# Node-block table loads, transpose and product order, and the split of the final normalisation between engines

A Trainium2 kernel in raw Bass, reviewed for correctness before it was run.

## The reference

~~~python
import numpy as np
import jax
import jax.numpy as jnp
def _softmax(x, axis=-1):
    return jax.nn.softmax(x, axis=axis)
def _gelu(x):
    return jax.nn.gelu(x, approximate=True)
def _silu(x):
    return jax.nn.silu(x)
def _sigmoid(x):
    return jax.nn.sigmoid(x)
def _layernorm(x, axis=-1, eps=1e-05):
    m = jnp.mean(x, axis=axis, keepdims=True)
    v = jnp.var(x, axis=axis, keepdims=True)
    return (x - m) / jnp.sqrt(v + eps)
def _scatter_add(tgt, idx, src, axis=0):
    return tgt.at[idx].add(src)
def _segment_sum(src, seg, n):
    return jax.ops.segment_sum(src, seg, n)
kernel_name = 'mk_gnn_resnorm_d2_gnn_r32_b10e23'
def setup_inputs(seed: int=0):
    np.random.seed(seed)
    _w = jnp.asarray
    def _rec_inputs():
        import jax
        import jax.numpy as jnp
        _gk = jax.random.key(seed)
        x = -0.0002117 + 1 * jax.random.normal(jax.random.fold_in(_gk, 1), (3125, 256), jnp.float32)
        src = jax.random.randint(jax.random.fold_in(_gk, 2), (50000,), 0, 3125, jnp.int32)
        dst = jnp.minimum((3125 * jax.random.uniform(jax.random.fold_in(_gk, 3), (50000,)) ** 2.0).astype(jnp.int32), 99999)
        _o = jnp.argsort(dst, stable=True)
        src = src[_o]
        dst = dst[_o]
        edge_attr_64 = 0.000102155 + 1.00015 * jax.random.normal(jax.random.fold_in(_gk, 12), (50000, 64), jnp.float32)
        edge_weight = jax.random.uniform(jax.random.fold_in(_gk, 14), (50000,), jnp.float32, 0.0, 1)
        return (x, src, dst, edge_attr_64, edge_weight)
    x, src, dst, edge_attr_64, edge_weight = _rec_inputs()
    def _L0_gnn_setup():
        import jax, jax.numpy as jnp
        import numpy as np
        N_NODES = 3125
        N_EDGES = 100000
        D_IN = 256
        UNITS = 256
        key = jax.random.key(seed)
        k1, k2, k3, k4, k5 = jax.random.split(key, 5)
        x = jax.random.normal(k1, (N_NODES, D_IN), dtype=jnp.float32)
        edge_row = jax.random.randint(k2, (N_EDGES,), 0, N_NODES, dtype=jnp.int64)
        edge_col = jax.random.randint(k3, (N_EDGES,), 0, N_NODES, dtype=jnp.int64)
        edge_val = jax.random.uniform(k4, (N_EDGES,), dtype=jnp.float32)
        kernel = jax.random.normal(k5, (D_IN, UNITS), dtype=jnp.float32) * (1.0 / np.sqrt(D_IN))
        bias = jnp.zeros((UNITS,), dtype=jnp.float32)
        return {'x': x, 'edge_row': edge_row, 'edge_col': edge_col, 'edge_val': edge_val, 'kernel': kernel, 'bias': bias}
    _L0_gnn_all = _L0_gnn_setup()
    _L0_gnn_in = {k: v for k, v in _L0_gnn_all.items() if k in ('kernel', 'bias')}
    del _L0_gnn_all
    def _L1_gnn_setup():
        import jax, jax.numpy as jnp
        import numpy as np
        N_NODES = 50000
        N_EDGES = 15625
        HDIM = 256
        EDIM = 64
        MSG_H = 512
        UPD_H = 512
        LN_EPS = 1e-05
        def _mlp(x, W1, b1, W2, b2):
            return jax.nn.relu(x @ W1 + b1) @ W2 + b2
        def _layer_norm(x, gamma, beta):
            mu = jnp.mean(x, axis=-1, keepdims=True)
            var = jnp.mean(jnp.square(x - mu), axis=-1, keepdims=True)
            return (x - mu) * jax.lax.rsqrt(var + LN_EPS) * gamma + beta
        key = jax.random.key(seed)
        ks = jax.random.split(key, 12)
        def lin_init(k, fan_in, fan_out):
            bound = 1.0 / np.sqrt(fan_in)
            return jax.random.uniform(k, (fan_in, fan_out), jnp.float32, -bound, bound)
        h = jax.random.normal(ks[0], (N_NODES, HDIM), jnp.float32)
        edge_index = jax.random.randint(ks[1], (2, N_EDGES), 0, N_NODES, jnp.int64)
        edge_attr = jax.random.normal(ks[2], (N_EDGES, EDIM), jnp.float32)
        eW1 = lin_init(ks[3], 2 * HDIM + EDIM, MSG_H)
        eb1 = jnp.zeros((MSG_H,), jnp.float32)
        eW2 = lin_init(ks[4], MSG_H, HDIM)
        eb2 = jnp.zeros((HDIM,), jnp.float32)
        nW1 = lin_init(ks[5], 2 * HDIM, UPD_H)
        nb1 = jnp.zeros((UPD_H,), jnp.float32)
        nW2 = lin_init(ks[6], UPD_H, HDIM)
        nb2 = jnp.zeros((HDIM,), jnp.float32)
        ln_gamma = jnp.ones((HDIM,), jnp.float32)
        ln_beta = jnp.zeros((HDIM,), jnp.float32)
        return {'h': h, 'edge_index': edge_index, 'edge_attr': edge_attr, 'eW1': eW1, 'eb1': eb1, 'eW2': eW2, 'eb2': eb2, 'nW1': nW1, 'nb1': nb1, 'nW2': nW2, 'nb2': nb2, 'ln_gamma': ln_gamma, 'ln_beta': ln_beta}
    _L1_gnn_all = _L1_gnn_setup()
    _L1_gnn_in = {k: v for k, v in _L1_gnn_all.items() if k in ('eW1', 'eb1', 'eW2', 'eb2', 'nW1', 'nb1', 'nW2', 'nb2', 'ln_gamma', 'ln_beta')}
    del _L1_gnn_all
    return {'x': x, 'src': src, 'dst': dst, 'edge_attr_64': edge_attr_64, 'edge_weight': edge_weight, 'L0_gnn_kernel': _L0_gnn_in['kernel'], 'L0_gnn_bias': _L0_gnn_in['bias'], 'L1_gnn_eW1': _L1_gnn_in['eW1'], 'L1_gnn_eb1': _L1_gnn_in['eb1'], 'L1_gnn_eW2': _L1_gnn_in['eW2'], 'L1_gnn_eb2': _L1_gnn_in['eb2'], 'L1_gnn_nW1': _L1_gnn_in['nW1'], 'L1_gnn_nb1': _L1_gnn_in['nb1'], 'L1_gnn_nW2': _L1_gnn_in['nW2'], 'L1_gnn_nb2': _L1_gnn_in['nb2'], 'L1_gnn_ln_gamma': _L1_gnn_in['ln_gamma'], 'L1_gnn_ln_beta': _L1_gnn_in['ln_beta']}
def reference(x, src, dst, edge_attr_64, edge_weight, L0_gnn_kernel, L0_gnn_bias, L1_gnn_eW1, L1_gnn_eb1, L1_gnn_eW2, L1_gnn_eb2, L1_gnn_nW1, L1_gnn_nb1, L1_gnn_nW2, L1_gnn_nb2, L1_gnn_ln_gamma, L1_gnn_ln_beta):
    import jax
    import jax.numpy as jnp
    def _L0_gnn_ref(x, edge_row, edge_col, edge_val, kernel, bias):
        import jax, jax.numpy as jnp
        import numpy as np
        N_NODES = 3125
        N_EDGES = 100000
        D_IN = 256
        UNITS = 256
        gathered = edge_val[:, None] * x[edge_col]
        agg = jax.ops.segment_sum(gathered, edge_row, num_segments=N_NODES)
        out = jnp.matmul(agg, kernel) + bias
        return jax.nn.relu(out)
    def _L1_gnn_ref(h, edge_index, edge_attr, eW1, eb1, eW2, eb2, nW1, nb1, nW2, nb2, ln_gamma, ln_beta):
        import jax, jax.numpy as jnp
        import numpy as np
        N_NODES = 50000
        N_EDGES = 15625
        HDIM = 256
        EDIM = 64
        MSG_H = 512
        UPD_H = 512
        LN_EPS = 1e-05
        def _mlp(x, W1, b1, W2, b2):
            return jax.nn.relu(x @ W1 + b1) @ W2 + b2
        def _layer_norm(x, gamma, beta):
            mu = jnp.mean(x, axis=-1, keepdims=True)
            var = jnp.mean(jnp.square(x - mu), axis=-1, keepdims=True)
            return (x - mu) * jax.lax.rsqrt(var + LN_EPS) * gamma + beta
        src = edge_index[0]
        dst = edge_index[1]
        m_in = jnp.concatenate([h[src], h[dst], edge_attr], axis=1)
        m = _mlp(m_in, eW1, eb1, eW2, eb2)
        agg = jax.ops.segment_sum(m, dst, num_segments=h.shape[0])
        h_upd = _mlp(jnp.concatenate([h, agg], axis=1), nW1, nb1, nW2, nb2)
        return _layer_norm(h + h_upd, ln_gamma, ln_beta)
    edge_index = jnp.stack([src, dst])
    x = _layernorm(x + _L0_gnn_ref(x, src, dst, edge_weight, L0_gnn_kernel, L0_gnn_bias), axis=-1)
    x = _layernorm(x + _L1_gnn_ref(x, edge_index, edge_attr_64, L1_gnn_eW1, L1_gnn_eb1, L1_gnn_eW2, L1_gnn_eb2, L1_gnn_nW1, L1_gnn_nb1, L1_gnn_nW2, L1_gnn_nb2, L1_gnn_ln_gamma, L1_gnn_ln_beta), axis=-1)
    return x
_drawn_inputs = setup_inputs
def setup_inputs(seed=0):
    import zlib
    import numpy as np
    out = dict(_drawn_inputs(seed))
    spreads = {'L0_gnn_bias': (0.0, 0.1),
     'L1_gnn_eb1': (0.0, 0.1),
     'L1_gnn_eb2': (0.0, 0.1),
     'L1_gnn_nb1': (0.0, 0.449),
     'L1_gnn_nb2': (0.0, 0.1),
     'L1_gnn_ln_gamma': (1.0, 0.2),
     'L1_gnn_ln_beta': (0.0, 0.1)}
    factors = {'edge_attr_64': 2.801}
    for name, (base, spread) in spreads.items():
        noise = np.random.default_rng([zlib.crc32(name.encode()), seed]).standard_normal(out[name].shape)
        drawn = base * np.exp(spread * noise) if base else spread * noise
        out[name] = jnp.asarray(drawn.astype(out[name].dtype))
    for name, factor in factors.items():
        out[name] = (out[name] * factor).astype(out[name].dtype)
    return out
~~~

## The kernel before

This version passed the check below.

Parts that the change does not touch are left out, as marked.

~~~python
from contextlib import ExitStack
import concourse.bass as bass
from concourse import mybir
F32 = mybir.dt.float32
BF16 = mybir.dt.bfloat16
I32 = mybir.dt.int32
ALU = mybir.AluOpType
ACT = mybir.ActivationFunctionType
AX = mybir.AxisListType
P = 128
W = 64
TPI = 8
HT = TPI // 2
GPI = TPI // 2
TABLES = 4
D = 256
HID = 512
EA = 64
BPI = 5
NPI = BPI * P
EPS = 1e-5
FAR = 1 << 20
def build(nc, a, out, n_nodes, n_tiles):
    NG = n_tiles // 2
    NB = -(-n_nodes // NPI) * BPI
    NP = NB * P
    NK = NP // W
    NW = -(-n_nodes // W)
    TR = NP + P
    CP = NG // 2
    NI = NB // BPI
    xk_d = nc.dram_tensor("xk_scratch", (NP, D), F32, kind="Internal").ap()
    table = [nc.dram_tensor(f"table{r}_scratch", (TR, D), F32, kind="Internal").ap() for r in range(TABLES)]
    A_d = nc.dram_tensor("A_scratch", (NP, HID), F32, kind="Internal").ap()
    B_d = nc.dram_tensor("B_scratch", (NP, HID), F32, kind="Internal").ap()
    hn_d = nc.dram_tensor("h_scratch", (NP, D), F32, kind="Internal").ap()
    hT_d = nc.dram_tensor("hT_scratch", (D, NP), F32, kind="Internal").ap()
    deg_d = nc.dram_tensor("deg_scratch", (1, NP), F32, kind="Internal").ap()
# ... lines 39 to 41 left out
    with ctx:
        def sb(c, name, shape, dt=F32):
            return c.enter_context(nc.sbuf_tensor(name, shape, dt))
        def pb(c, name, shape, dt=F32):
            return c.enter_context(nc.psum_tensor(name, shape, dt))
        def sem(name):
            return ctx.enter_context(nc.semaphore(name))
        def sems(name, n):
            return [sem(f"{name}{i}") for i in range(n)]
        def over_tiles(eng, body):
            body(0, True, False)
            with eng.Fori(1, n_tiles // TPI - 1) as i:
                body(eng.snap(i * TPI), False, False)
            body(n_tiles - TPI, False, True)
        def ahead(work, t, g, start, end):
            if g < GPI:
                work(t, g, start)
            elif not end:
                work(t + TPI, g - GPI, False)
        def over_blocks(eng, body):
            body(0, True, False)
            with eng.Fori(1, NI - 1) as i:
                body(i, False, False)
            body(NI - 1, False, True)
        turn = sem("turn")
        def gate(eng):
            eng.sem_inc(turn, 1)
        def before(k, per, slots):
            q = k - 1
            while (q % per) % slots != k % slots:
                q -= 1
            return q + 1
        iota = sb(ctx, "iota", [P, W])
        iota64 = sb(ctx, "iota64", [P, W])
        pid = sb(ctx, "pid", [P, 1])
        pmod = sb(ctx, "pmod", [P, 1])
# ... lines 78 to 91 left out
        S = sb(ctx, "S", [P, NK, HID])
# ... lines 93 to 130 left out
        with st:
# ... lines 132 to 160 left out
            with nc.Block() as block:
                @block.sync
                def _(sp):
                    xT = a["xT"].rearrange("(c p) n -> p c n", p=P)
                    def body(i, start, end):
                        for s in range(BPI):
                            if not start:
                                sp.wait_ge(s_xmm, i * BPI + (s + 1 - BPI))
                            sp.dma_start(xt[:, s, :, :], xT[:, :, bass.ds(i * NPI + s * P, P)]).then_inc(s_xt[s], 16)
                    sp.dma_start(kw[:, :, :], a["K"].rearrange("(c p) n -> p c n", p=P)).then_inc(s_kw, 16)
                    sp.dma_start(chk[:, :, :], a["dst_row"].rearrange("o (p g e) -> (o p) g e", g=2, e=2 * P)).then_inc(s_chk, 16)
                    sp.dma_start(first_i[:, :], a["dst_row"][:, 0:n_tiles * P:2 * P], allow_slow_non_contiguous=True).then_inc(s_first, 16)
                    sp.dma_start(dci[:, :], a["dst_col"]).then_inc(s_dst, 16)
                    sp.dma_start(sci[:, :], a["src_col"]).then_inc(s_src, 16)
                    sp.dma_start(w_c[:, :], a["w_col"]).then_inc(s_w, 16)
                    over_blocks(sp, body)
                    sp.dma_start(wa[:, :, :], a["eW1"][0:D, :].rearrange("(c p) n -> p c n", p=P)).then_inc(n_w, 16)
                    sp.dma_start(wb[:, :, :], a["eW1"][D:2 * D, :].rearrange("(c p) n -> p c n", p=P)).then_inc(n_w, 16)
                    sp.dma_start(eb1[:, :], a["eb1"].broadcast_to([P, HID])).then_inc(n_w, 16)
                    sp.dma_start(nw1[:, :, :], a["nW1"].rearrange("(c p) n -> p c n", p=P)).then_inc(f_w, 16)
# ... lines 181 to 183 left out
                    sp.dma_start(nb1[:, :], a["nb1_col"]).then_inc(f_w, 16)
                    sp.dma_start(gam[:, :], a["gamma"].broadcast_to([P, D])).then_inc(f_gb, 16)
                    sp.dma_start(bet[:, :], a["beta"].broadcast_to([P, D])).then_inc(f_gb, 16)
                    sp.dma_start(nb2[:, :], a["nb2"].broadcast_to([P, D])).then_inc(f_gb, 16)
                    sp.wait_ge(s_w, 16)
                @block.scalar
# ... lines 190 to 313 left out
        def neighbour_sum(first_pass):
            st = ExitStack()
            with st:
# ... lines 317 to 337 left out
                NTAB = 6
                with nc.Block() as block:
# ... lines 340 to 360 left out
                    def _(dve):
# ... lines 362 to 368 left out
                        def body(t, start, end):
                            for hh in range(2):
# ... lines 371 to 394 left out
                                if not start:
                                    for j in range(HT * hh, HT * hh + HT):
                                        dve.wait_ge(c_add[j], t * 2)
                                dve.tensor_tensor(idx[:, js], jump[:, js], src_c[:, cols], ALU.add).then_inc(c_idx, HT)
                        def jumps(t, hh):
                            return t // HT + (NTAB + hh + 1)
                        over_tiles(dve, body)
                        if first_pass:
                            dve.wait_ge(c_count, n_tiles + 1)
                            dve.tensor_copy(degc[:, :], ps_d[0:W, 0:NK]).then_inc(c_deg, 1)
                            dve.wait_ge(c_degt, 1)
                            dve.tensor_copy(degr[:, :], ps_t[0:NK, 0:W]).then_inc(c_deg, 1)
                    @block.tensor
                    def _(pe):
# ... lines 409 to 411 left out
                        def body(t, start, end):
                            for hh in range(2):
                                if not start:
                                    pe.wait_ge(c_pickc, t + HT * hh + HT - TPI)
                                for j in range(HT * hh, HT * hh + HT):
                                    pe.wait_ge(c_hot, t + j + 1)
                                    pe.matmul(ps_p[:, hh, (j % HT) * P:(j % HT + 1) * P], whot[:, j, :], same[:, j, :],
                                              start=True, stop=True).then_inc(c_pick, 1)
                                if first_pass:
                                    pe.wait_ge(c_digit, t + HT * hh + HT)
                                    for j in range(HT * hh, HT * hh + HT):
                                        mm = pe.matmul(ps_d[0:W, 0:NK], lohot[:, j, :], hihot[:, j, :], start=False, stop=False)
                                    mm.then_inc(c_count, HT)
                                pe.wait_ge(c_pickc, t + HT * hh + HT)
                                for j in range(HT * hh, HT * hh + HT):
# ... lines 427 to 430 left out
                                    pe.matmul(ps_m[:, j // 2, (j % 2) * D:(j % 2 + 1) * D], pick[:, j, :], win[:, j // 2, :],
                                              start=True, stop=True).then_inc(c_msg, 1)
                        over_tiles(pe, body)
                        if first_pass:
                            pe.matmul(ps_d[0:W, 0:NK], none[:, :], none[:, 0:NK], start=False, stop=True).then_inc(c_count, 1)
                            pe.wait_ge(c_deg, 1)
                            pe.transpose(ps_t[0:NK, 0:W], degc[:, :], ident[0:W, 0:W]).then_inc(c_degt, 1)
                    @block.scalar
                    def _(act):
# ... lines 440 to 455 left out
                    def _(pool):
                        def body(t, start, end):
                            for j in range(TPI):
# ... lines 459 to 462 left out
                                if j >= TABLES:
                                    pool.wait_ge(c_add[j - TABLES], t * 2 + 16)
                                elif not start:
                                    pool.wait_ge(c_add[j - TABLES + TPI], t * 2)
                                gate(pool)
                                pool.indirect_dma_start(table[j % TABLES][:, :], bass.IndirectOffsetOnAxis(ap=idx[:, j:j + 1], axis=0),
                                                        msg[:, j, :], None, compute_op=ALU.add).then_inc(c_add[j], 16)
                        pool.memset(win[W:P, :, :], 0.0).then_inc(c_zero, 1)
                        over_tiles(pool, body)
# ... lines 472 to 510 left out
        with st:
# ... lines 512 to 518 left out
            vare = sb(st, "vare", [P, BPI])
            rstd = sb(st, "rstd", [P, BPI])
            h = sb(st, "h", [P, BPI, D])
            hT = sb(st, "hT", [P, BPI, 2, P])
            ao = sb(st, "ao", [P, BPI, HID])
            bo = sb(st, "bo", [P, BPI, HID])
            ps_t = pb(st, "ps_th", [P, 2, 512])
            ps_ab = pb(st, "ps_ab", [P, 4, HID])
            with nc.Block() as block:
                @block.gpsimd
                def _(pool):
                    pool.memset(half[:, :], -0.5).then_inc(n_half, 1)
                    def load(i):
                        for r in range(TABLES):
                            pool.dma_start(part[:, r, :, :], table[r][bass.ds(i * NPI, NPI), :].rearrange("(s p) c -> p s c", p=P)).then_inc(n_in, 16)
                        pool.dma_start(xin[:, :, :], a["x"][bass.ds(i * NPI, NPI), :].rearrange("(s p) c -> p s c", p=P)).then_inc(n_in, 16)
                    def root(i):
                        pool.wait_ge(n_var, i + 1)
                        if not isinstance(i, int) or i:
                            pool.wait_ge(n_h, i * BPI)
                        pool.tensor_tensor(rstd[:, :], vare[:, :], half[:, :], ALU.pow).then_inc(n_rs, 1)
                    load(0)
                    pool.wait_ge(n_half, 1)
                    root(0)
                    pool.wait_ge(n_w, 48)
                    def body(i, start, end):
                        if not end:
                            load(i + 1)
                        for s in range(BPI):
                            if s == 3 and not end:
                                root(i + 1)
                            pool.wait_ge(n_abc, i * (2 * BPI) + (2 * s + 2))
                            pool.tensor_tensor(bo[:, s, :], bo[:, s, :], eb1[:, :], ALU.add).then_inc(n_b, 1)
                    over_blocks(pool, body)
                @block.vector
                def _(dve):
                    def body(i, start, end):
                        dve.wait_ge(n_in, i * (16 * (TABLES + 1)) + 16 * (TABLES + 1))
                        if not start:
                            dve.wait_ge(n_h, i * BPI)
                        dve.tensor_tensor(pair0[:, :, :], part[:, 0, :, :], part[:, 1, :, :], ALU.add)
                        dve.tensor_tensor(part[:, 2, :, :], part[:, 2, :, :], part[:, 3, :, :], ALU.add).then_inc(n_sum, 1)
                        dve.wait_ge(n_sum, i * 5 + 1)
                        dve.tensor_tensor(pair0[:, :, :], pair0[:, :, :], part[:, 2, :, :], ALU.add).then_inc(n_sum, 1)
                        dve.wait_ge(n_sum, i * 5 + 2)
                        dve.scalar_tensor_tensor(pre[:, :, :], pair0[:, :, :], 0.0, xin[:, :, :], ALU.max, ALU.add).then_inc(n_sum, 1)
                        dve.wait_ge(n_sum, i * 5 + 3)
                        for s in range(BPI):
                            ins = dve.bn_stats(stats[:, s, :], pre[:, s, :])
                        ins.then_inc(n_sum, 1)
                        dve.wait_ge(n_sum, i * 5 + 4)
                        gate(dve)
                        for s in range(BPI):
                            ins = dve.bn_aggr(mv[:, s, :], stats[:, s, :])
                        ins.then_inc(n_sum, 1)
                        dve.wait_ge(n_sum, i * 5 + 5)
                        dve.tensor_scalar(vare[:, :], mv[:, :, 1], EPS, None, ALU.add).then_inc(n_var, 1)
                        dve.wait_ge(n_rs, i + 1)
                        for s in range(BPI):
                            if not start:
                                dve.wait_ge(n_t, i * BPI + (s + 1 - BPI))
                                dve.wait_ge(n_st[s], i * 64)
                            dve.tensor_scalar(h[:, s, :], pre[:, s, :], mv[:, s, 0:1], rstd[:, s:s + 1], ALU.subtract,
                                              ALU.mult).then_inc(n_h, 1)
                    over_blocks(dve, body)
                @block.tensor
                def _(pe):
                    pe.wait_ge(n_w, 48)
                    def body(i, start, end):
                        for s in range(BPI):
                            pe.wait_ge(n_h, i * BPI + (s + 1))
                            if not start or s >= 2:
                                pe.wait_ge(n_tc, i * BPI + before(s, BPI, 2))
                            for c in range(2):
                                mm = pe.transpose(ps_t[:, s % 2, c * P:(c + 1) * P], h[:, s, c * P:(c + 1) * P], ident[:, :])
                            mm.then_inc(n_t, 1)
                            pe.wait_ge(n_tc, i * BPI + (s + 1))
                            for z, w in enumerate((wa, wb)):
                                slot = (2 * s + z) % 4
                                if not start or s >= 2:
                                    pe.wait_ge(n_abc, i * (2 * BPI) + before(2 * s + z, 2 * BPI, 4))
                                for c in range(2):
                                    mm = pe.matmul(ps_ab[:, slot, :], hT[:, s, c, :], w[:, c, :], start=c == 0, stop=c == 1)
                                mm.then_inc(n_ab, 1)
                    over_blocks(pe, body)
                @block.scalar
                def _(act):
                    def body(i, start, end):
                        for s in range(BPI):
                            act.wait_ge(n_t, i * BPI + (s + 1))
                            if not start:
                                act.wait_ge(n_ab, i * (2 * BPI) + (2 * s + 2 - 2 * BPI))
                                act.wait_ge(n_st[s], i * 64)
                            act.copy(hT[:, s, :, :], ps_t[:, s % 2, 0:2 * P].rearrange("p (c n) -> p c n", c=2)).then_inc(n_tc, 1)
                            for z in range(2):
                                act.wait_ge(n_ab, i * (2 * BPI) + (2 * s + z + 1))
                                act.copy((bo if z else ao)[:, s, :], ps_ab[:, (2 * s + z) % 4, :]).then_inc(n_abc, 1)
                    over_blocks(act, body)
                @block.sync
                def _(sp):
                    hT_v = hT_d.rearrange("(c p) n -> p c n", p=P)
                    def body(i, start, end):
                        for s in range(BPI):
                            rows = bass.ds(i * NPI + s * P, P)
                            sp.wait_ge(n_tc, i * BPI + (s + 1))
                            sp.dma_start(hT_v[:, :, rows], hT[:, s, :, :]).then_inc(n_st[s], 16)
                            sp.wait_ge(n_h, i * BPI + (s + 1))
                            sp.dma_start(hn_d[rows, :], h[:, s, :]).then_inc(n_st[s], 16)
                            sp.wait_ge(n_abc, i * (2 * BPI) + (2 * s + 1))
                            sp.dma_start(A_d[rows, :], ao[:, s, :]).then_inc(n_st[s], 16)
                            sp.wait_ge(n_b, i * BPI + (s + 1))
                            sp.dma_start(B_d[rows, :], bo[:, s, :]).then_inc(n_st[s], 16)
                    over_blocks(sp, body)
                    for s in range(BPI):
                        sp.wait_ge(n_st[s], 64 * NI)
        node_weights.close()
        m_tab = sem("m_tab")
        m_wc = sem("m_wc")
        m_ea = sems("m_ea", 2)
        m_drow = sems("m_drow", 2)
        m_idx = sem("m_idx")
        m_win = sems("m_win", GPI)
        m_gat = sems("m_gat", TPI)
        m_row = sem("m_row")
        m_hot = sem("m_hot")
# ... lines 644 to 649 left out
        def message_sum(first_pass):
            st = ExitStack()
            with st:
# ... lines 653 to 669 left out
                with nc.Block() as block:
# ... lines 671 to 693 left out
                    def _(pool):
                        def body(t, start, end):
                            for j in range(TPI):
# ... lines 697 to 700 left out
                                pool.indirect_dma_start(pre[:, j, :], None, A_d[:, :],
                                                        bass.IndirectOffsetOnAxis(ap=gidx[:, j:j + 1], axis=0),
                                                        compute_op=ALU.add).then_inc(m_gat[j], 16)
                        over_tiles(pool, body)
                    @block.vector
                    def _(dve):
# ... lines 707 to 724 left out
                        def pick_hots(t, g, start):
# ... lines 726 to 729 left out
                            dve.tensor_scalar(lhs[0:W, 2 * g:2 * g + 2, :], drow[:, 2 * g:2 * g + 2, :],
                                              winid[0:W, bass.ds(t // 2 + g, 1)], None, ALU.is_equal).then_inc(m_hot, 2)
                        def sum_hots(t, g, start):
                            if not start:
                                dve.wait_ge(m_agg, t + 2 * g + 2 - TPI)
                            dve.scalar_tensor_tensor(wrow[:, g, :], iota[:, :], res[:, bass.ds(t // 2 + g, 1)], iota64[:, :],
                                                     ALU.is_lt, ALU.add).then_inc(m_row, 1)
                            dve.wait_ge(m_row, t // 2 + (g + 1))
                            for j in (2 * g, 2 * g + 1):
                                dve.tensor_scalar(hot[:, j, :], wrow[:, g, :], rel[:, bass.ds(t + j, 1)], None,
                                                  ALU.is_equal).then_inc(m_hots, 1)
                        def to_s(at, t, g, start):
# ... lines 742 to 745 left out
                            dve.scalar_tensor_tensor(S[:, bass.ds(at, 1), :], ps_a[:, g:g + 1, :], above[:, grp],
                                                     S[:, bass.ds(at, 1), :], ALU.mult, ALU.add).then_inc(m_out, 1)
                            dve.scalar_tensor_tensor(S[:, bass.ds(at + 1, 1), :], ps_a[:, g:g + 1, :], below[:, grp],
                                                     S[:, bass.ds(at + 1, 1), :], ALU.mult, ALU.add).then_inc(m_out, 1)
                        for g in range(GPI):
                            pick_hots(0, g, True)
# ... lines 752 to 765 left out
                    def _(act):
                        def copies(t, g, start):
                            for j in (2 * g, 2 * g + 1):
                                act.wait_ge(m_pre, t + j + 1)
                                if not start:
                                    act.wait_ge(m_relu, t + j + 1 - TPI)
                                act.copy(pre[:, j, :], ps_p[:, j % HT, :]).then_inc(m_copy, 1)
                        def relus(t, g, start):
                            for j in (2 * g, 2 * g + 1):
# ... lines 775 to 778 left out
                        def indices(t, g):
                            act.copy(gidx[:, 2 * g:2 * g + 2], src_c[:, bass.ds(t + 2 * g, 2)]).then_inc(m_idx, 2)
                        for g in range(GPI):
                            indices(0, g)
# ... lines 783 to 791 left out
                    def _(pe):
                        pe.wait_ge(m_wc, 16 * GPI)
                        def products(t, g, start):
                            if g % 2 == 0:
                                pe.wait_ge(m_ea[g // 2], t * 2 + 16)
                            pe.wait_ge(m_win[g], t * 2 + 16)
                            pe.wait_ge(m_hot, t + 2 * g + 2)
                            for j in (2 * g, 2 * g + 1):
                                if not start or j >= HT:
                                    pe.wait_ge(m_copy, t + j + 1 - HT)
                                pe.matmul(ps_p[:, j % HT, :], lhs[:, j, :], rhs[:, g, :], start=True, stop=True).then_inc(m_pre, 1)
                        def sums(t, g, start):
                            if not start:
                                pe.wait_ge(m_out, t + 2 * g + 2 - TPI)
                            pe.wait_ge(m_hots, t + 2 * g + 2)
                            for j in (2 * g, 2 * g + 1):
                                pe.wait_ge(m_relu, t + j + 1)
                                q = W * (j % 2)
                                pe.matmul(ps_a[q:q + W, g, :], hot[:, j, :], hid[:, j, :], start=True, stop=True).then_inc(m_agg, 1)
                        for g in range(GPI):
                            products(0, g, True)
# ... lines 813 to 825 left out
        f_tc = sem("f_tc")
        f_ts = sem("f_ts")
        f_g4 = sem("f_g4")
        f_a = sem("f_a")
        f_z = sem("f_z")
        f_u = sem("f_u")
        f_o = sem("f_o")
        f_y = sem("f_y")
        f_seq = sem("f_seq")
        f_var = sem("f_var")
        f_rs = sem("f_rs")
        f_n = sem("f_n")
        f_g = sem("f_g")
        f_out = sem("f_out")
        f_st = sem("f_st")
        NV = NPI // 2
        KV = NV // W
        st = ExitStack()
        with st:
            half = sb(st, "half2", [P, BPI])
            sst = sb(st, "sst", [P, 2 * KV, HID])
            hT = sb(st, "hT2", [P, 2, NPI])
            deg = sb(st, "deg2", [P, NPI])
            aT = sb(st, "aT", [P, 2, NPI])
            hin = sb(st, "hin", [P, BPI, D])
# ... lines 851 to 862 left out
            with nc.Block() as block:
                @block.sync
                def _(sp):
                    hT_v = hT_d.rearrange("(c p) n -> p c n", p=P)
                    def body(i, start, end):
                        if not start:
                            sp.wait_ge(f_t, i * 8)
                        sp.dma_start(sst[:, :, :], S[:, bass.ds(i * (2 * KV), 2 * KV), :]).then_inc(f_s, 16)
                        if not start:
                            sp.wait_ge(f_z, i * 8)
                            gate(sp)
                            sp.wait_ge(f_a, i * 4)
                        sp.dma_start(hT[:, :, :], hT_v[:, :, bass.ds(i * NPI, NPI)]).then_inc(f_h, 16)
                        sp.dma_start(deg[:, :], deg_d[:, bass.ds(i * NPI, NPI)].broadcast_to([P, NPI])).then_inc(f_h, 16)
                        if not start:
                            sp.wait_ge(f_y, i * BPI)
                        sp.dma_start(hin[:, :, :], hn_d[bass.ds(i * NPI, NPI), :].rearrange("(s p) c -> p s c", p=P)).then_inc(f_hin, 16)
                    over_blocks(sp, body)
                @block.tensor
                def _(pe):
                    pe.wait_ge(f_w, 80)
                    def body(i, start, end):
                        pe.wait_ge(f_s, i * 16 + 16)
                        for v in range(2):
                            for c in range(4):
                                if not start or v or c >= 2:
                                    pe.wait_ge(f_ts, i * 8 + (4 * v + c - 1))
                                for k in range(KV):
                                    mm = pe.transpose(ps_s[:, c % 2, k * P:(k + 1) * P],
                                                      sst[:, KV * v + k, c * P:(c + 1) * P], ident[:, :])
                                mm.then_inc(f_t, 1)
                        for v in range(2):
                            pe.wait_ge(f_ts, i * 8 + (4 * v + 4))
                            for f in range(2):
# ... lines 897 to 900 left out
                                for c in range(4):
                                    mm = pe.matmul(ps_z[:, f, 0:NV], w2[:, c, f * P:(f + 1) * P], sT[:, v, c, :],
                                                   start=c == 0, stop=c == 3)
                                mm.then_inc(f_g4, 1)
                        pe.wait_ge(f_h, i * 32 + 32)
                        for v in range(2):
                            for m in range(4):
# ... lines 908 to 913 left out
                                for c in range(4):
                                    src = hT if c < 2 else aT
                                    mm = pe.matmul(ps_z[:, m % 2, 0:NV], nw1[:, c, m * P:(m + 1) * P],
                                                   src[:, c % 2, v * NV:(v + 1) * NV], start=c == 0, stop=c == 3)
                                mm.then_inc(f_z, 1)
                        for s in range(BPI):
                            pe.wait_ge(f_u, i * 8 + (8 if (s + 1) * P > NV else 4))
                            if not start or s >= 2:
                                pe.wait_ge(f_y, i * BPI + before(s, BPI, 2))
                            for m in range(4):
                                mm = pe.matmul(ps_o[:, s % 2, 0:D], uT[:, m, s * P:(s + 1) * P], nw2[:, m, :],
                                               start=m == 0, stop=m == 3)
                            mm.then_inc(f_o, 1)
                    over_blocks(pe, body)
                @block.scalar
# ... lines 929 to 936 left out
                                act.copy(sT[:, v, c, :].rearrange("p (k n) -> p k n", n=W),
                                         ps_s[:, c % 2, 0:KV * P].rearrange("p (k n) -> p k n", n=P)[:, :, 0:W]).then_inc(f_tc, 1)
                        for v in range(2):
                            for m in range(4):
                                act.wait_ge(f_z, i * 8 + (4 * v + m + 1))
                                if not start:
                                    act.wait_ge(f_o, i * BPI)
                                act.activation(uT[:, m, v * NV:(v + 1) * NV], ps_z[:, m % 2, 0:NV], ACT.Relu,
                                               bias=nb1[:, m:m + 1]).then_inc(f_u, 1)
                    over_blocks(act, body)
                @block.vector
                def _(dve):
                    def norm(i, q, src):
                        for s in range(BPI):
                            ins = dve.bn_stats(stats[:, s, :], src[:, s, :])
                        ins.then_inc(f_seq, 1)
                        dve.wait_ge(f_seq, i * 4 + (2 * q + 1))
                        gate(dve)
                        for s in range(BPI):
                            ins = dve.bn_aggr(mv[:, s, :], stats[:, s, :])
                        ins.then_inc(f_seq, 1)
                        dve.wait_ge(f_seq, i * 4 + (2 * q + 2))
                        dve.tensor_scalar(vare[:, :], mv[:, :, 1], EPS, None, ALU.add).then_inc(f_var, 1)
                        dve.wait_ge(f_rs, i * 2 + (q + 1))
                    def norms(i):
                        dve.wait_ge(f_y, i * BPI + BPI)
                        norm(i, 0, y)
                        for s in range(BPI):
                            ins = dve.tensor_scalar(y2[:, s, :], y[:, s, :], mv[:, s, 0:1], rstd[:, s:s + 1], ALU.subtract, ALU.mult)
                        ins.then_inc(f_n, 1)
                        dve.wait_ge(f_g, i * 2 + 2)
                        norm(i, 1, y)
                        for s in range(BPI):
                            ins = dve.tensor_scalar(y2[:, s, :], y[:, s, :], mv[:, s, 0:1], rstd[:, s:s + 1], ALU.subtract, ALU.mult)
                        ins.then_inc(f_out, 1)
                    def body(i, start, end):
                        for v in range(2):
                            for c in range(4):
                                dve.wait_ge(f_tc, i * 8 + (4 * v + c + 1))
                                half_t = sT[:, v, c, :].rearrange("p (k n) -> p k n", n=W)
                                dve.tensor_tensor(half_t, ps_s[:, c % 2, 0:KV * P].rearrange("p (k n) -> p k n", n=P)[:, :, W:P],
                                                  half_t, ALU.add).then_inc(f_ts, 1)
                        dve.wait_ge(f_h, i * 32 + 32)
                        if not start:
                            dve.wait_ge(f_z, i * 8)
                        for v in range(2):
                            for f in range(2):
                                dve.wait_ge(f_g4, i * 4 + (2 * v + f + 1))
                                dve.scalar_tensor_tensor(aT[:, f, v * NV:(v + 1) * NV], deg[:, v * NV:(v + 1) * NV], eb2[:, f:f + 1],
                                                         ps_z[:, f, 0:NV], ALU.mult, ALU.add).then_inc(f_a, 1)
                        if not start:
                            norms(i - 1)
                            dve.wait_ge(f_out, i)
                        dve.wait_ge(f_hb, i * 2 + 2)
                        for s in range(BPI):
                            dve.wait_ge(f_o, i * BPI + (s + 1))
                            dve.tensor_tensor(y[:, s, :], ps_o[:, s % 2, 0:D], hin[:, s, :], ALU.add).then_inc(f_y, 1)
                    over_blocks(dve, body)
                    norms(NI - 1)
                @block.gpsimd
                def _(pool):
                    pool.memset(half[:, :], -0.5).then_inc(f_half, 1)
                    pool.wait_ge(f_half, 1)
                    pool.wait_ge(f_gb, 48)
                    def row(v):
                        return v[:, None, :].broadcast_to([P, BPI, D])
                    def norms(i, end):
                        pool.wait_ge(f_var, i * 2 + 1)
                        pool.tensor_tensor(rstd[:, :], vare[:, :], half[:, :], ALU.pow).then_inc(f_rs, 1)
                        pool.wait_ge(f_n, i + 1)
                        pool.tensor_tensor(y2[:, :, :], y2[:, :, :], row(gam), ALU.mult).then_inc(f_g, 1)
                        pool.wait_ge(f_g, i * 2 + 1)
                        pool.tensor_tensor(y[:, :, :], y2[:, :, :], hbeta[:, :, :], ALU.add).then_inc(f_g, 1)
                        pool.wait_ge(f_var, i * 2 + 2)
                        pool.tensor_tensor(rstd[:, :], vare[:, :], half[:, :], ALU.pow).then_inc(f_rs, 1)
                        pool.wait_ge(f_out, i + 1)
                        if not end:
                            pool.dma_start(out[bass.ds(i * NPI, NPI), :].rearrange("(s p) c -> p s c", p=P), y2[:, :, :]).then_inc(f_st, 16)
                        else:
                            left = n_nodes - (NI - 1) * NPI
                            whole = left // P
                            at = (NI - 1) * NPI
                            stores = 0
                            if whole:
                                pool.dma_start(out[at:at + whole * P, :].rearrange("(s p) c -> p s c", p=P), y2[:, 0:whole, :]).then_inc(f_st, 16)
                                stores += 1
                            if left % P:
                                pool.dma_start(out[at + whole * P:n_nodes, :], y2[0:left % P, whole, :]).then_inc(f_st, 16)
                                stores += 1
                            pool.wait_ge(f_st, 16 * (NI - 1 + stores))
                    def body(i, start, end):
                        if not start:
                            norms(i - 1, False)
                        pool.wait_ge(f_hin, i * 16 + 16)
                        pool.tensor_tensor(hbeta[:, :, :], hin[:, :, :], row(bet), ALU.add).then_inc(f_hb, 1)
                        pool.wait_ge(f_hb, i * 2 + 1)
                        pool.tensor_tensor(hin[:, :, :], hin[:, :, :], row(nb2), ALU.add).then_inc(f_hb, 1)
                        if not start:
                            pool.wait_ge(f_st, i * 16)
                    over_blocks(pool, body)
                    norms(NI - 1, True)
def kernel(x, src, dst, edge_attr_64, edge_weight, L0_gnn_kernel, L0_gnn_bias, L1_gnn_eW1, L1_gnn_eb1, L1_gnn_eW2,
           L1_gnn_eb2, L1_gnn_nW1, L1_gnn_nb1, L1_gnn_nW2, L1_gnn_nb2, L1_gnn_ln_gamma, L1_gnn_ln_beta):
    import numpy as np
    import concourse.bacc as bacc
    from concourse.bass_utils import run_bass_kernel_spmd
    nodes, edges = x.shape[0], src.shape[0]
    tiles = -(-edges // (TPI * P)) * TPI
    pad = tiles * P - edges
    NP = -(-nodes // NPI) * NPI
    x = np.concatenate([np.asarray(x), np.zeros((NP - nodes, D), np.float32)])
# ... lines 1048 to 1075 left out
    aps = {n: nc.dram_tensor(f"in_{n}", v.shape, mybir.dt.from_np(v.dtype), kind="ExternalInput").ap() for n, v in ins.items()}
    out = nc.dram_tensor("out", (nodes, D), F32, kind="ExternalOutput").ap()
# ... lines 1078 to 1080 left out
~~~

## The change

The change takes work off the GpSimd queue and shortens dependency chains in the two node phases. Table and `x` loads move to the sync queue and are prefetched a block ahead. TensorE and ScalarE do the transpose for row block `s + 1` before the products and copies of block `s`. In the last phase the gamma multiply and the `hbeta` add are folded into two `scalar_tensor_tensor` passes on VectorE, so GpSimd only computes `rstd`, prepares `hin` and `hbeta`, and stores.

~~~diff
--- before.py
+++ after.py
@@ -57,13 +57,15 @@
             if g < GPI:
                 work(t, g, start)
             elif not end:
                 work(t + TPI, g - GPI, False)
-        def over_blocks(eng, body):
+        def over_blocks(eng, body, peeled=1):
             body(0, True, False)
-            with eng.Fori(1, NI - 1) as i:
-                body(i, False, False)
-            body(NI - 1, False, True)
+            if NI - peeled > 1:
+                with eng.Fori(1, NI - peeled) as i:
+                    body(i, False, False)
+            for i in range(max(1, NI - peeled), NI):
+                body(i, False, i == NI - 1)
         turn = sem("turn")
         def gate(eng):
             eng.sem_inc(turn, 1)
         def before(k, per, slots):
@@ -527,24 +529,17 @@
             with nc.Block() as block:
                 @block.gpsimd
                 def _(pool):
                     pool.memset(half[:, :], -0.5).then_inc(n_half, 1)
-                    def load(i):
-                        for r in range(TABLES):
-                            pool.dma_start(part[:, r, :, :], table[r][bass.ds(i * NPI, NPI), :].rearrange("(s p) c -> p s c", p=P)).then_inc(n_in, 16)
-                        pool.dma_start(xin[:, :, :], a["x"][bass.ds(i * NPI, NPI), :].rearrange("(s p) c -> p s c", p=P)).then_inc(n_in, 16)
                     def root(i):
                         pool.wait_ge(n_var, i + 1)
                         if not isinstance(i, int) or i:
                             pool.wait_ge(n_h, i * BPI)
                         pool.tensor_tensor(rstd[:, :], vare[:, :], half[:, :], ALU.pow).then_inc(n_rs, 1)
-                    load(0)
                     pool.wait_ge(n_half, 1)
                     root(0)
                     pool.wait_ge(n_w, 48)
                     def body(i, start, end):
-                        if not end:
-                            load(i + 1)
                         for s in range(BPI):
                             if s == 3 and not end:
                                 root(i + 1)
                             pool.wait_ge(n_abc, i * (2 * BPI) + (2 * s + 2))
@@ -583,43 +578,63 @@
                     over_blocks(dve, body)
                 @block.tensor
                 def _(pe):
                     pe.wait_ge(n_w, 48)
-                    def body(i, start, end):
-                        for s in range(BPI):
-                            pe.wait_ge(n_h, i * BPI + (s + 1))
+                    def transposes(i, s, start):
+                        pe.wait_ge(n_h, i * BPI + (s + 1))
+                        if not start or s >= 2:
+                            pe.wait_ge(n_tc, i * BPI + before(s, BPI, 2))
+                        for c in range(2):
+                            mm = pe.transpose(ps_t[:, s % 2, c * P:(c + 1) * P], h[:, s, c * P:(c + 1) * P], ident[:, :])
+                        mm.then_inc(n_t, 1)
+                    def products(i, s, start):
+                        pe.wait_ge(n_tc, i * BPI + (s + 1))
+                        for z, w in enumerate((wa, wb)):
+                            slot = (2 * s + z) % 4
                             if not start or s >= 2:
-                                pe.wait_ge(n_tc, i * BPI + before(s, BPI, 2))
+                                pe.wait_ge(n_abc, i * (2 * BPI) + before(2 * s + z, 2 * BPI, 4))
                             for c in range(2):
-                                mm = pe.transpose(ps_t[:, s % 2, c * P:(c + 1) * P], h[:, s, c * P:(c + 1) * P], ident[:, :])
-                            mm.then_inc(n_t, 1)
-                            pe.wait_ge(n_tc, i * BPI + (s + 1))
-                            for z, w in enumerate((wa, wb)):
-                                slot = (2 * s + z) % 4
-                                if not start or s >= 2:
-                                    pe.wait_ge(n_abc, i * (2 * BPI) + before(2 * s + z, 2 * BPI, 4))
-                                for c in range(2):
-                                    mm = pe.matmul(ps_ab[:, slot, :], hT[:, s, c, :], w[:, c, :], start=c == 0, stop=c == 1)
-                                mm.then_inc(n_ab, 1)
+                                mm = pe.matmul(ps_ab[:, slot, :], hT[:, s, c, :], w[:, c, :], start=c == 0, stop=c == 1)
+                            mm.then_inc(n_ab, 1)
+                    def body(i, start, end):
+                        transposes(i, 0, start)
+                        for s in range(BPI):
+                            if s + 1 < BPI:
+                                transposes(i, s + 1, start)
+                            products(i, s, start)
                     over_blocks(pe, body)
                 @block.scalar
                 def _(act):
-                    def body(i, start, end):
-                        for s in range(BPI):
-                            act.wait_ge(n_t, i * BPI + (s + 1))
-                            if not start:
-                                act.wait_ge(n_ab, i * (2 * BPI) + (2 * s + 2 - 2 * BPI))
-                                act.wait_ge(n_st[s], i * 64)
-                            act.copy(hT[:, s, :, :], ps_t[:, s % 2, 0:2 * P].rearrange("p (c n) -> p c n", c=2)).then_inc(n_tc, 1)
+                    def transposed(i, s, start):
+                        act.wait_ge(n_t, i * BPI + (s + 1))
+                        if not start:
+                            act.wait_ge(n_ab, i * (2 * BPI) + (2 * s + 2 - 2 * BPI))
+                            act.wait_ge(n_st[s], i * 64)
+                        act.copy(hT[:, s, :, :], ps_t[:, s % 2, 0:2 * P].rearrange("p (c n) -> p c n", c=2)).then_inc(n_tc, 1)
+                    def body(i, start, end):
+                        transposed(i, 0, start)
+                        for s in range(BPI):
+                            if s + 1 < BPI:
+                                transposed(i, s + 1, start)
                             for z in range(2):
                                 act.wait_ge(n_ab, i * (2 * BPI) + (2 * s + z + 1))
                                 act.copy((bo if z else ao)[:, s, :], ps_ab[:, (2 * s + z) % 4, :]).then_inc(n_abc, 1)
                     over_blocks(act, body)
                 @block.sync
                 def _(sp):
                     hT_v = hT_d.rearrange("(c p) n -> p c n", p=P)
-                    def body(i, start, end):
-                        for s in range(BPI):
+                    def load(i):
+                        for r in range(TABLES):
+                            sp.dma_start(part[:, r, :, :], table[r][bass.ds(i * NPI, NPI), :].rearrange("(s p) c -> p s c", p=P)).then_inc(n_in, 16)
+                        sp.dma_start(xin[:, :, :], a["x"][bass.ds(i * NPI, NPI), :].rearrange("(s p) c -> p s c", p=P)).then_inc(n_in, 16)
+                    load(0)
+                    sp.wait_ge(n_var, 1)
+                    load(1)
+                    def body(i, start, end):
+                        for s in range(BPI):
+                            if s == 3 and not (isinstance(i, int) and i + 2 >= NI):
+                                sp.wait_ge(n_var, i + 2)
+                                load(i + 2)
                             rows = bass.ds(i * NPI + s * P, P)
                             sp.wait_ge(n_tc, i * BPI + (s + 1))
                             sp.dma_start(hT_v[:, :, rows], hT[:, s, :, :]).then_inc(n_st[s], 16)
                             sp.wait_ge(n_h, i * BPI + (s + 1))
@@ -627,9 +642,9 @@
                             sp.wait_ge(n_abc, i * (2 * BPI) + (2 * s + 1))
                             sp.dma_start(A_d[rows, :], ao[:, s, :]).then_inc(n_st[s], 16)
                             sp.wait_ge(n_b, i * BPI + (s + 1))
                             sp.dma_start(B_d[rows, :], bo[:, s, :]).then_inc(n_st[s], 16)
-                    over_blocks(sp, body)
+                    over_blocks(sp, body, peeled=2)
                     for s in range(BPI):
                         sp.wait_ge(n_st[s], 64 * NI)
         node_weights.close()
         m_tab = sem("m_tab")
@@ -834,9 +849,8 @@
         f_seq = sem("f_seq")
         f_var = sem("f_var")
         f_rs = sem("f_rs")
         f_n = sem("f_n")
-        f_g = sem("f_g")
         f_out = sem("f_out")
         f_st = sem("f_st")
         NV = NPI // 2
         KV = NV // W
@@ -945,8 +959,9 @@
                                                bias=nb1[:, m:m + 1]).then_inc(f_u, 1)
                     over_blocks(act, body)
                 @block.vector
                 def _(dve):
+                    dve.wait_ge(f_gb, 48)
                     def norm(i, q, src):
                         for s in range(BPI):
                             ins = dve.bn_stats(stats[:, s, :], src[:, s, :])
                         ins.then_inc(f_seq, 1)
@@ -956,17 +971,22 @@
                             ins = dve.bn_aggr(mv[:, s, :], stats[:, s, :])
                         ins.then_inc(f_seq, 1)
                         dve.wait_ge(f_seq, i * 4 + (2 * q + 2))
                         dve.tensor_scalar(vare[:, :], mv[:, :, 1], EPS, None, ALU.add).then_inc(f_var, 1)
-                        dve.wait_ge(f_rs, i * 2 + (q + 1))
                     def norms(i):
                         dve.wait_ge(f_y, i * BPI + BPI)
                         norm(i, 0, y)
                         for s in range(BPI):
-                            ins = dve.tensor_scalar(y2[:, s, :], y[:, s, :], mv[:, s, 0:1], rstd[:, s:s + 1], ALU.subtract, ALU.mult)
+                            ins = dve.scalar_tensor_tensor(y2[:, s, :], y[:, s, :], mv[:, s, 0:1], gam[:, :], ALU.subtract, ALU.mult)
                         ins.then_inc(f_n, 1)
-                        dve.wait_ge(f_g, i * 2 + 2)
+                        dve.wait_ge(f_n, i * 2 + 1)
+                        dve.wait_ge(f_rs, i * 2 + 1)
+                        for s in range(BPI):
+                            ins = dve.scalar_tensor_tensor(y[:, s, :], y2[:, s, :], rstd[:, s:s + 1], hbeta[:, s, :], ALU.mult, ALU.add)
+                        ins.then_inc(f_n, 1)
+                        dve.wait_ge(f_n, i * 2 + 2)
                         norm(i, 1, y)
+                        dve.wait_ge(f_rs, i * 2 + 2)
                         for s in range(BPI):
                             ins = dve.tensor_scalar(y2[:, s, :], y[:, s, :], mv[:, s, 0:1], rstd[:, s:s + 1], ALU.subtract, ALU.mult)
                         ins.then_inc(f_out, 1)
                     def body(i, start, end):
@@ -990,8 +1010,10 @@
                         dve.wait_ge(f_hb, i * 2 + 2)
                         for s in range(BPI):
                             dve.wait_ge(f_o, i * BPI + (s + 1))
                             dve.tensor_tensor(y[:, s, :], ps_o[:, s % 2, 0:D], hin[:, s, :], ALU.add).then_inc(f_y, 1)
+                        if not start:
+                            dve.wait_ge(f_st, i * 16)
                     over_blocks(dve, body)
                     norms(NI - 1)
                 @block.gpsimd
                 def _(pool):
@@ -1002,12 +1024,8 @@
                         return v[:, None, :].broadcast_to([P, BPI, D])
                     def norms(i, end):
                         pool.wait_ge(f_var, i * 2 + 1)
                         pool.tensor_tensor(rstd[:, :], vare[:, :], half[:, :], ALU.pow).then_inc(f_rs, 1)
-                        pool.wait_ge(f_n, i + 1)
-                        pool.tensor_tensor(y2[:, :, :], y2[:, :, :], row(gam), ALU.mult).then_inc(f_g, 1)
-                        pool.wait_ge(f_g, i * 2 + 1)
-                        pool.tensor_tensor(y[:, :, :], y2[:, :, :], hbeta[:, :, :], ALU.add).then_inc(f_g, 1)
                         pool.wait_ge(f_var, i * 2 + 2)
                         pool.tensor_tensor(rstd[:, :], vare[:, :], half[:, :], ALU.pow).then_inc(f_rs, 1)
                         pool.wait_ge(f_out, i + 1)
                         if not end:
@@ -1030,10 +1048,8 @@
                         pool.wait_ge(f_hin, i * 16 + 16)
                         pool.tensor_tensor(hbeta[:, :, :], hin[:, :, :], row(bet), ALU.add).then_inc(f_hb, 1)
                         pool.wait_ge(f_hb, i * 2 + 1)
                         pool.tensor_tensor(hin[:, :, :], hin[:, :, :], row(nb2), ALU.add).then_inc(f_hb, 1)
-                        if not start:
-                            pool.wait_ge(f_st, i * 16)
                     over_blocks(pool, body)
                     norms(NI - 1, True)
 def kernel(x, src, dst, edge_attr_64, edge_weight, L0_gnn_kernel, L0_gnn_bias, L1_gnn_eW1, L1_gnn_eb1, L1_gnn_eW2,
            L1_gnn_eb2, L1_gnn_nW1, L1_gnn_nb1, L1_gnn_nW2, L1_gnn_nb2, L1_gnn_ln_gamma, L1_gnn_ln_beta):
~~~

## The check

The check is the build for the chip, then a run in the instruction-level simulator with its race detector on. The run must end, and the outputs must be finite and agree with the reference within bounds. The ways it can end:

A. it passes
B. a data race: two accesses to the same memory (SBUF, PSUM or DRAM) that nothing orders, a PSUM bank conflict among them
C. a semaphore race: a wait that different increments can meet, or an increment or clear that is not ordered with a wait and can change what the wait sees
D. deadlock or hang: instructions wait on each other for ever, whether the build finds the cycle, the simulator stops, or the run times out
E. NaN or inf turns up in an output or on the way
F. wrong values: finite, but they differ from the reference by more than the check allows
G. a read of memory that was never written or still holds another tile's data, or an access out of bounds
H. the build refuses the kernel: no space, an operand or instruction that the hardware rules do not allow, or a check of the builder such as low-precision accumulation
I. the chip stops the program with an error

## The review, before the run

Numbers used: 3125 nodes give NI = 5 and NP = 3200, with BPI = 5.

**Loop peeling.** With `peeled=1`, the loop is `Fori(1, 4)` followed by `body(4, False, True)`, as before. With `peeled=2`, it is `Fori(1, 3)`, then bodies 3 and 4 with Python integers. The sync engine issues load(0) and load(1) by hand, load(2) in body 0, and load(3) and load(4) in the loop. The test `i + 2 >= NI` skips bodies 3 and 4. That makes five loads, matching the DVE waits of `i * 80 + 80`. The last one reads rows 2560 to 3200, inside both `x` and the tables.

**`part` and `xin` reuse.** load(i+2) follows `sp.wait_ge(n_var, i + 2)`. DVE raises `n_var` for trip i+1 only after `n_sum` has covered every read of `part` and `xin` in that trip. Only one batch of five DMAs is ever open on `n_in`, so no partial count can satisfy a wait.

**Deadlock through the new wait.** In body(i) the sync engine stops at s == 3 until DVE reaches `vare` of trip i+1.
- DVE first needs its `h` loop of trip i, which waits for `n_st[s]` at `i * 64`. Those are stores of trips up to i-1, already issued.
- It also needs `root(i)`, which GpSimd runs in body(i-1), and load(i+1), issued in body(i-1) or by hand.
- Nothing in that chain needs the sync engine's s = 3 or s = 4 stores of trip i. There is no cycle.

**Tables written in an earlier block.** GpSimd scatters into `table[r]`, and now another engine reads it. The closing waits are in lines not shown. The old loads had no wait of their own either. `A_d` is likewise written by sync DMAs and gathered later by GpSimd, and SBUF is reused across blocks by different engines. This rests on the boundary between blocks and deserves the least trust.

**TensorE and ScalarE order.** TensorE runs T0 T1 P0 T2 P1 T3 P2 T4 P3 P4, and ScalarE runs C0 C1 A0 C2 A1 C3 A2 C4 A3 A4.
- `before(s, 5, 2)` gives 0, -1, 1, 2, 3, so each `ps_t` bank is rewritten only after its last copy. T(s+1) uses the other bank from C(s).
- P2 needs C2 and both of A0's copies; all precede it without needing P2. C4 needs T4, issued after P2, and A2 needs only P2. Every step has its supplier earlier.
- `hT[:, s]` keeps its `n_ab` and `n_st[s]` waits. The `ao` and `bo` copies come after the `n_st[s]` wait for the same s.
- The order of increments on `n_t`, `n_tc`, `n_ab` and `n_abc` is unchanged.

**Final norm, `y2`.** VectorE now writes `y2` before any `f_rs` wait, so the old GpSimd wait would no longer protect it. `dve.wait_ge(f_st, i * 16)` closes body(i), before norms(i), and covers stores 0 to i-1. store(i-1) needs only `f_out` at i, which precedes that wait, so it cannot hang. The tail needs 16 * (4 + 2) = 96, since 565 rows are left, in two stores.

**`f_n`, `f_rs`, `f_var`.** `f_n` rises twice per trip and is waited at `i * 2 + 1` and `i * 2 + 2`. `vare` is rewritten only after `f_rs` of the previous root. `rstd` is rewritten after `f_var` at `i * 2 + 2`, which follows the `f_n` wait covering its readers. `mv` is rewritten after the first pass completes.

**`hbeta` and `gam`.** GpSimd writes the next `hbeta` only after `f_out` shows the DVE reads are done. DVE has waited for `f_hb` at `i * 2 + 2`, and for `f_gb` at 48 before reading `gam`.

**Values and operands.** ((y - mean) * gam) * rstd + hbeta equals the old expression up to fp32 rounding. The operand order matches the existing `aT` call. All operands are fp32 and `[P, 256]`, with `[P, 1]` scalars. The Trainium skill's VectorE page warns that a same-engine read-after-write needs a semaphore; both new passes have an `f_n` wait.

**Space.** No new tile or bank is added, and one semaphore is removed. Dynamic sync DMAs with this rearrange already exist for `hin`.

Chances: A 0.88, B 0.04, C 0.01, D 0.02, E 0.01, F 0.01, G 0.01, H 0.02, I 0.00.

Forecast: A

## The result

The version passed the check.

## Which parts matter

Each of these was run through the same check:

- the change without its part at lines 606 to 622 (from `def body(i, start, end):`) of the kernel before: deadlocked ("DeadlockException: Deadlock detected! / simulate(): machine quiescent with 51 timeline(s) still parked — deadlock: /   core 0 I-2421: parked on SemWait { wait: SyncWait { sync_type: semaphore, id: 160, ant_name: Some("n_var"), wait_mode: sem_ge_imm, wait_value: Some(1), wait_reg: None }, receive_overhead_ns: 35 }")

## Why

**Loads on the sync queue.** GpSimd no longer raises `n_in`. The sync engine now does, through `load(0)`, `load(1)` and `load(i + 2)`. With NI = 5 that is one load in body 0, two in the loop and two by hand. DVE asks for `i * 80 + 80` in each of five trips, so the counts meet.

The run with a part left out bears on this. Counted from the hunk headers, lines 606 to 622 hold ScalarE's old order and the top of the sync program, where `load` is added. Without that part no engine loads `part` or `xin`.
- In code order GpSimd runs the memset, the `n_half` wait, then `root(0)` with `pool.wait_ge(n_var, i + 1)`, which is 1. DVE's first statement in body(0) is the `n_in` wait for 80, well before the `vare` line that raises `n_var`.
- GpSimd therefore waits for DVE, and DVE waits for loads that nobody issues. The tool names `n_var` with `wait_value: Some(1)`. In that version the only wait shown with this semaphore and value is `root(0)`.
- That DVE stands at `n_in` follows from the code; the printed message does not show it. This is a missing producer, not a cycle.

**Reuse of `part` and `xin`.** `sp.wait_ge(n_var, i + 2)` precedes `load(i + 2)`. DVE raises that count after the `n_sum` waits that cover its reads in trip i + 1. A wait for `i + 1` would let the new load land while DVE may still read the old one (not run). The gate cannot close a cycle. DVE's `vare` of trip i + 1 needs the stores of trip i - 1, `load(i + 1)` and `root(i)`, none of which needs the sync stores of trip i after s = 2.

**Transposes one block ahead.** `pe.wait_ge(n_tc, i * BPI + before(s, BPI, 2))` gives 0, -1, 1, 2, 3 over s. Each `ps_t` bank is rewritten only after ScalarE has copied its last content. By the code this wait repeats one already made: `products(i, 0, start)` stands before the transpose for s = 2 in TensorE's program and has waited for the copy of s = 0 on `n_tc`, and the later steps follow the same pattern. Products keep their `n_abc` wait on four banks.

**`y2` in the final norm.** VectorE now writes `y2` in its first pass before its `f_rs` wait, where the old first pass came after it. The order against the store DMA comes from `dve.wait_ge(f_st, i * 16)` at the end of body(i). It covers stores 0 to i - 1, and `norms(i)` comes later. Leaving the wait on GpSimd would let the first pass of `norms(i)` overwrite rows that store i - 1 still reads (not run). Since DVE waits before it can raise the next `f_out`, stores of two different blocks are never in flight on `f_st` together.

**`vare`, `rstd`, `hbeta`.** The `f_rs` wait left `norm` but stands before pass 2 and before the last pass, so `vare` is rewritten only after GpSimd has read it. The second `rstd` follows `f_var` at `i * 2 + 2`, which DVE reaches after `f_n` at `i * 2 + 2`. GpSimd rewrites `hbeta` after waiting for `f_out`.

**Values.** `(y - mean) * gam`, then `* rstd + hbeta`, equals the old expression up to rounding.

**What stays open.** The left-out run removes the ScalarE reordering and the loads together, so it does not test the reordering alone. By the waits, ScalarE's old order would not itself deadlock with the new TensorE order (not run). No run isolates the final-norm change. The hand-over of the tables from the earlier block rests on lines left out; the pass says only that the detector found no race.

## On a chip

The pass says nothing about whether the moved loads and the skewed transposes save time; nothing shown measures that. The Trainium skill's DMA page sets a limit of 65,535 descriptors per engine on the sync queue. By the code, one `[128, 5, 256]` load has 640 contiguous 1 KiB runs over 16 engines, about 40 each, so that limit is not in play, but no chip run is shown.

## The review in hindsight

The forecast was right. Two steps decided it. The first followed the new sync wait back through DVE and GpSimd and found "Nothing in that chain needs the sync engine's s = 3 or s = 4 stores of trip i." The second saw that VectorE now writes `y2` early and that "`dve.wait_ge(f_st, i * 16)` closes body(i), before norms(i)". The load count, "That makes five loads", is tested only in part by the left-out run: with none of those loads the program stops, but the run does not test the number five.

The place named as least trusted, the tables crossing from one block to the next, gave no trouble. The review could not close it because the lines are left out, and it said so and kept 0.04 on B. There is no real flaw in the reasoning.

## What to carry to other kernels

When loads move from one engine's queue to another, count the increments on their semaphore again, peeled trips included: in the run with the new loads left out, the program deadlocked. When a write moves to an earlier point or to another engine, find every wait that used to stand between it and the last reader, and check that the engine that now writes is still ordered after that reader. Here the wait on `f_st` moved to VectorE, whose first write to `y2` no longer waits for `f_rs`, and the version passed.
